# A change to a kernel

A Trainium2 kernel in raw Bass. Each change is traced through the code before it is run; then its result is given, and at the end why.

## The inputs

From the reference program:

~~~python
kernel_name = 'mk_flamingo_gated_d1_seqx_r4_0a0707'
~~~

The reference program's inputs, by name, type and shape:

~~~text
x: float32 [4, 1024, 256]
ctx_768: float32 [4, 154, 192]
mask_BxS2_bk0: bool [4, 154]
g_xattn: float32 [1]
g_ffn: float32 [1]
L0_xattn_W_q: float32 [256, 512]
L0_xattn_W_k: float32 [192, 512]
L0_xattn_W_v: float32 [192, 512]
L0_xattn_W_o: float32 [512, 256]
L0_xattn_b_o: float32 [256]
L0_ffn_gate_w: float32 [32, 256]
L0_ffn_e_bias: float32 [32]
L0_ffn_up_w: float32 [32, 128, 256]
L0_ffn_down_w: float32 [32, 256, 128]
L0_ffn_shared_up_w: float32 [512, 256]
L0_ffn_shared_down_w: float32 [256, 512]
~~~

## The kernel

This version passes the check below. Parts that the changes do not touch are left out, as marked.

~~~python
from contextlib import ExitStack
import concourse.bass as bass
from concourse import mybir
F32 = mybir.dt.float32
BF16 = mybir.dt.bfloat16
I32 = mybir.dt.int32
U32 = mybir.dt.uint32
U8 = mybir.dt.uint8
ALU = mybir.AluOpType
ACT = mybir.ActivationFunctionType
AX_X = mybir.AxisListType.X
P = 128
EPS = 1e-5
BIG = 3.0e38
RSQRT_MAGIC = 1597463007.0
ROUTED_SCALE = 2.5
N_TOK, D = 4096, 256
NB, J = 4, 154
NH, DH, INNER = 8, 64, 512
KC, MC = D // P, INNER // P
NE, NG, GE, TOPG, TOPK = 32, 8, 4, 4, 6
NT = N_TOK // P
TB = 4
NBLK = NT // TB
HJ = NH * J
NCH = -(-HJ // P)
# ... lines 27 to 29 left out
REGION = N_TOK + P
# ... lines 31 to 50 stand in the diff
SEG_END = (12, 20, 28, NT)
DONE = [-(-((TOPK * P * t + NE * (P - 1)) // P) // 2) for t in SEG_END[:-1]]
# ... lines 53 to 56 left out
def flamingo_block(nc, x, ctx_t, mask, g_xattn, g_ffn, w_q, w_k, w_v, w_o, b_o, gate_t, e_bias,
                   w_sh, w_moe, consts, out):
    x_tiles = x.rearrange("(t p) d -> p t d", p=P)
# ... lines 60 to 63 left out
    with ExitStack() as ctx:
        def sb(name, shape, dt):
            return ctx.enter_context(nc.sbuf_tensor(name, shape, dt))
        def sem(name):
            return ctx.enter_context(nc.semaphore(name))
# ... lines 69 to 77 stand in the diff
        down_sh = w_shared[:, 1024:2048].rearrange("p (s n) -> p s n", s=4)
        gate_w = sb("gate_w", [P, KC, NE], F32)
        cst = sb("cst", [P, C_ALL], F32)
        ident = cst[:, C_EYE:C_EYE + P]
        iota_e = cst[:, C_IOTA:C_IOTA + NE]
# ... lines 83 to 89 stand in the diff
        gates = sb("gates", [P, 2], F32)
        tanh_g = sb("tanh_g", [P, 2], F32)
        tri_bf = sb("tri_bf", [P, P], BF16)
        ones_bf = sb("ones_bf", [P, P], BF16)
        pad_row = sb("pad_row", [P, ROW], F32)
        st1 = sb("st1", [P, 4, 6], F32)
        mv1 = sb("mv1", [P, NT, 2], F32)
        rstd1 = sb("rstd1", [P, NT], F32)
# ... lines 98 to 102 left out
        x_n1 = sb("x_n1", [P, 2, D], F32)
        x1t = sb("x1t", [P, KC, P], F32)
        x_n2 = sb("x_n2", [P, 8, ROW], F32)
        mid = sb("mid", [P, 12 * ROW + 2 * 1024], F32)
# ... lines 107 to 110 left out
        h_shared = [h_late, h_odd] * 3 + [h_late, h_late]
# ... lines 112 to 118 stand in the diff
        h_t = att[:, 1536:2048].rearrange("p (r n) -> p r n", r=2)
        x2t = [a.rearrange("p (c n) -> p c n", c=KC) for a in (
# ... lines 121 to 124 left out
        parts_sb = [a.rearrange("p (k d) -> p k d", k=TOPK) for a in (
            big[:, TAIL:TAIL + TOPK * D], big[:, TAIL + TOPK * D:TAIL + 2 * TOPK * D],
            x_n2[:, :, :].rearrange("p t d -> p (t d)")[:, 0:TOPK * D])]
# ... lines 128 to 144 stand in the diff
        sel = sb("sel", [P, TB, NE], BF16)
        run = sb("run", [P, (NSEG + 1) * NE], BF16)
# ... lines 147 to 157 stand in the diff
        pair_w = sb("pair_w", [P, 4, 4, 2], F32)
# ... lines 159 to 180 stand in the diff
        s_const = sem("constants_loaded")
        s_mrow = sem("mask_row_loaded")
        s_sh = sem("shared_weights_loaded")
        s_we = [sem(f"expert_weights_loaded_{i}") for i in range(3)]
        s_clr = sem("buffers_cleared")
# ... lines 186 to 192 stand in the diff
        s_xn1 = sem("normed_1")
# ... lines 194 to 201 left out
        s_rs = sem("sum_inverted")
# ... lines 203 to 208 stand in the diff
        s_x2p = sem("normed_2_t_psum")
# ... lines 210 to 215 left out
        s_dn2 = sem("late_shared_out_psum")
# ... lines 217 to 222 stand in the diff
        s_slot = sem("slots_ready")
# ... lines 224 to 228 left out
        s_tab = sem("tile_table_psum")
        s_end = sem("expert_ends_ready")
        s_row = sem("tile_table_ready")
# ... lines 232 to 244 left out
        s_pl2 = [sem(f"late_parts_loaded_{i}") for i in range(N_LAST)]
# ... lines 246 to 288 stand in the diff
                sp.load(regs[q % 4], end_i[0:1, 4 * q:4 * q + 4])
                for j in range(4):
                    at = sp.snap(regs[q % 4][j], min_val=0, max_val=DUMMY)
                    sp.dma_start(rows[bass.ds(at, P), :], pad_row[:]).then_inc(s_zf, 16)
# ... lines 293 to 314 left out
            for i in range(4):
                sp.wait_ge(s_ys[i], 32 * (N_PAIRS // 4))
            for i in range(N_LAST):
                sp.dma_start(sums[:, i, :, :].rearrange("p k d -> p (k d)"), part_tiles[NT - N_LAST + i]).then_inc(s_pl2[i], 16)
            for t in range(PART_LOAD[100], NT - N_LAST):
                store(t)
# ... lines 321 to 341 stand in the diff
                nc.gpsimd.tensor_tensor(p3, p3, rsum[:, T % 2, :].unsqueeze(2).broadcast_to([P, NH, J]),
                                        ALU.mult).then_inc(s_pn, 1)
# ... lines 344 to 362 left out
        def _(act):
# ... lines 364 to 380 left out
            for g, (kind, b, n) in enumerate(groups):
                if g % 2:
                    continue
                bank = RING_BANKS[g % 7]
                act.wait_ge(s_mp, g + 1)
                if g == FIRST_Q + 1:
# ... lines 387 to 406 stand in the diff
                    act.wait_ge(s_ptp, 3 * T - 6)
# ... lines 408 to 412 left out
# ... lines 413 to 421 stand in the diff
                    act.wait_ge(s_dn, 2 * (i - 1))
                h = h_shared[i][:, s, :]
                A.activation(h, ps[:, s, :], ACT.Relu).then_inc(s_relu, 1)
# ... lines 425 to 436 left out
            def save_x2t(b, j):
                act.wait_ge(s_x2p, 2 * b + j + 1)
                if b == NBLK - 1:
                    act.wait_ge(s_av, NT)
                A.activation(x2t[b][:, :, 256 * j:256 * j + 256].rearrange("p c (t n) -> p c t n", t=2),
                             ps[:, 5 - j, :].rearrange("p (t c n) -> p c t n", t=2, c=KC), ACT.Copy).then_inc(s_x2t, 1)
# ... lines 443 to 458 stand in the diff
# ... lines 459 to 465 left out
# ... lines 466 to 471 stand in the diff
# ... lines 472 to 527 left out
        def _(dve):
# ... lines 529 to 547 left out
            V.tensor_scalar(mask_bf[:].rearrange("p b j -> p (b j)"), mask_u8, -1.0, BIG / DH, ALU.add, ALU.mult).then_inc(s_mask, 1)
# ... lines 549 to 571 stand in the diff
                    continue
                bank = RING_BANKS[g % 7]
                dve.wait_ge(s_mp, g + 1)
# ... lines 575 to 599 stand in the diff
                V.tensor_reduce(nmax[:, T % 2, h:h + n], ps[:, q, 0:n * J].rearrange("p (a j) -> p a j", a=n),
                                op=ALU.max, axis=AX_X, negate=True).then_inc(s_max, 1)
            def invert(T):
                dve.wait_ge(s_exp, 3 * T + 3)
# ... lines 604 to 609 stand in the diff
                dve.drain()
                V.bn_aggr(mv2[:, T % (2 * TB), :], st2[:])
            def norm_out(b):
# ... lines 613 to 619 stand in the diff
                    T = TB * b + i
                    V.tensor_scalar(normed(T)[:, 0:D], x_all[:, T, :], mv[:, i, 0:1], rstd2[:, i:i + 1],
                                    ALU.subtract, ALU.mult).then_inc(s_xn2, 1)
            def add_shared(i, h):
                dve.wait_ge(s_dn, 2 * i + h + 1)
                x2 = x_all[:, TB * i + 2 * h:TB * i + 2 * h + 2, :].rearrange("p t d -> p (t d)")
                V.scalar_tensor_tensor(x2, ps[:, 6 + h, :], tanh_g[:, 1:2], x2, ALU.mult, ALU.add).then_inc(s_acc, 1)
            def add_late(t):
                dve.wait_ge(s_dn2, t - TB * GAP + 1)
                V.scalar_tensor_tensor(x_all[:, t, :], ps[:, 5, t % 2 * D:(t % 2 + 1) * D], tanh_g[:, 1:2], x_all[:, t, :],
# ... lines 630 to 637 stand in the diff
                V.tensor_tensor(biased[:], score[:], bias_e[:].unsqueeze(1).broadcast_to([P, TB, NE]), ALU.add)
# ... lines 639 to 645 left out
# ... lines 646 to 694 stand in the diff
                V.tensor_scalar(total[:], total[:], 1e-20, None, ALU.add)
                dve.drain()
                V.reciprocal(total[:], total[:])
# ... lines 698 to 726 stand in the diff
                    norm_in(T + 2)
# ... lines 728 to 736 stand in the diff
                    router_groups((T - 8) // 4)
                if T % 4 == 1 and T >= 9:
# ... lines 739 to 758 stand in the diff
            dve.drain()
            V.tensor_copy(tiles_c, tiles_i)
# ... lines 761 to 785 stand in the diff
            def pick_rows(q):
                for p in (2 * q, 2 * q + 1):
                    dve.wait_ge(s_ld[p % 6], 32 * (p // 6 + 1))
# ... lines 789 to 795 stand in the diff
                V.tensor_tensor(pick[:], r[:, :, R_W:R_W + 2 * TOPK].rearrange("p a (c k) -> p a c k", c=2),
# ... lines 797 to 853 left out
        def _(pe):
# ... lines 855 to 873 left out
            for g, (kind, b, n) in enumerate(groups):
# ... lines 875 to 901 stand in the diff
            pe.wait_ge(s_mv, saved(1, len(groups) - 1))
# ... lines 903 to 937 left out
            def probs_t(T, g):
# ... lines 939 to 945 left out
                else:
                    pe.wait_ge(s_pt, 3 * T + 1)
                for c in range(4 * g, min(4 * g + 4, NCH)):
# ... lines 949 to 964 stand in the diff
                if j == 1:
                    pe.wait_ge(s_pt, 3 * min(TB * b + 6, NT))
                elif b >= 1:
                    pe.wait_ge(s_rkr, b)
                for i in range(2):
                    T = TB * b + 2 * j + i
                    for c in range(KC):
                        ins = nc.tensor.transpose(ps[:, 5 - j, i * 256 + c * P:i * 256 + (c + 1) * P],
                                                  normed(T)[:, c * P:(c + 1) * P], ident)
# ... lines 974 to 984 stand in the diff
                    pe.wait_ge(s_slot, b)
# ... lines 986 to 992 left out
            def up(i, s):
                if i == 0 and s == 0:
                    pe.wait_ge(s_sh, 16)
                    pe.wait_ge(s_exp, 3 * NT)
                if i == 0 and s == 3:
                    pe.wait_ge(s_pt, 3 * NT)
                if s == 0:
                    pe.wait_ge(s_x2t, 2 * i + 2)
                if i >= 1:
                    pe.wait_ge(s_relu, 4 * i + s - 3)
                for c in range(KC):
                    ins = M(ps[:, s, :], up_sh[:, c, s, :], x2t[i][:, c, :], start=c == 0, stop=c == KC - 1)
                ins.then_inc(s_up, 1)
# ... lines 1006 to 1024 left out
            def down_late(t):
# ... lines 1026 to 1029 left out
                for s in range(4):
# ... lines 1031 to 1055 stand in the diff
                    normed_2_t((T - 7) // 4, 0)
# ... lines 1057 to 1063 stand in the diff
            up(1, 1)
# ... lines 1065 to 1070 stand in the diff
            ranks(7)
            down(1)
            pe.wait_ge(s_slot, NBLK)
# ... lines 1074 to 1079 left out
            M(ps[:, 4, 384:512], cum_tri, tiles_f, start=True, stop=True, skip_group_check=True).then_inc(s_cum, 1)
# ... lines 1081 to 1087 stand in the diff
            for s in range(4):
# ... lines 1089 to 1166 left out
def kernel(x, ctx_768, mask_BxS2_bk0, g_xattn, g_ffn, L0_xattn_W_q, L0_xattn_W_k, L0_xattn_W_v, L0_xattn_W_o,
# ... lines 1168 to 1183 left out
    up, down = np.asarray(L0_ffn_up_w), np.asarray(L0_ffn_down_w)
# ... lines 1185 to 1187 left out
    sdn = np.asarray(L0_ffn_shared_down_w).reshape(D, 4, P).transpose(2, 1, 0).reshape(P, -1)
# ... lines 1189 to 1195 stand in the diff
    consts[:, C_EXP] = np.arange(P) % NE
# ... lines 1197 to 1222 left out
~~~

## The check

Each version is built for the chip and then run in the instruction-level simulator with its race detector on. The run must end, and the outputs must be finite and agree with the reference within bounds. A version can fail by a data race, a semaphore race, a deadlock, NaN or inf, wrong values, a read of memory that it has not written, or a refusal by the build. The simulator fills memory that was never written with NaN and refuses most reads of bytes that still belong to an earlier tile.

## Change 1, to the kernel above

~~~diff
--- before.py
+++ after.py
@@ -31,20 +31,24 @@
 N_TILES = 224
 N_PAIRS = N_TILES // 2
 DUMMY = NE * REGION
-WIN = P + 2 * J + P
-U_SIZE, K_SIZE = NCH * D, MC * NB * J
-K_AT = NB * U_SIZE
-Q_AT = K_AT + K_SIZE
-PROB_AT = Q_AT + MC * P
+WIN = P + J + P
+CHUNK_HEADS = [tuple(h for h in range(NH) if h * J < (c + 1) * P and (h + 1) * J > c * P) for c in range(NCH)]
+CHUNK_AT = [DH * sum(len(CHUNK_HEADS[i]) for i in range(c)) for c in range(NCH + 1)]
+V_GROUPS = ((0, 4), (4, 8), (8, 10))
+V_SIZE = CHUNK_AT[NCH]
+V_AT = NT * D
+K_AT = V_AT + NB * V_SIZE
+PROB_AT = K_AT + MC * NB * J
+Q_AT = PROB_AT + NCH * P
+ATT_AT = Q_AT + MC * P
 TAIL = NE * 512
 RING_BANKS = (0, 1, 2, 3, 4, 5, 7)
-FIRST_Q = 31
-EARLY_1 = 10
-AV = [(m, c) for m in range(MC) for c in range(NCH) if c * P < (2 * m + 2) * J and (c + 1) * P > 2 * m * J]
+FIRST_Q = 15
+HEAD_ORDER = ((0, 0), (1, 1), (0, 1), (1, 2), (2, 2), (3, 3), (2, 3), (3, 4), (4, 4), (5, 6), (4, 5), (5, 7), (4, 6),
+              (6, 7), (7, 8), (6, 8), (7, 9))
 C_EYE, C_IOTA, C_BASE, C_TRI, C_CUM, C_TILE, C_EXP, C_SEG, C_PAD, C_DST = 0, 128, 160, 192, 320, 448, 672, 673, 674, 675
 C_ALL = C_DST + TB * TOPK
 R_ID, R_W, R_TO, R_BASE, ROW = D, D + TOPK, D + 2 * TOPK, D + 3 * TOPK, D + 3 * TOPK + 2
-EARLY_2 = 15
 GAP = 7
 NSEG = 4
 ROW_0 = DUMMY - TOPK * N_TOK
@@ -69,9 +73,11 @@
         ps = ctx.enter_context(nc.psum_tensor("ps", [P, 8, 512], F32))
         x_all = sb("x_all", [P, NT, D], F32)
         big = sb("big", [P, TAIL + 4 * TB * P + TB * ROW + 560], F32)
-        maps_u = [big[:, b * U_SIZE:(b + 1) * U_SIZE].rearrange("p (c n) -> p c n", c=NCH) for b in range(NB)]
-        k_all = big[:, K_AT:Q_AT].rearrange("p (m n) -> p m n", m=MC)
-        q_t = big[:, Q_AT:PROB_AT].rearrange("p (m n) -> p m n", m=MC)
+        x_in = big[:, 0:V_AT].rearrange("p (t d) -> p t d", t=NT)
+        v_all = [big[:, V_AT + b * V_SIZE:V_AT + (b + 1) * V_SIZE] for b in range(NB)]
+        k_all = big[:, K_AT:PROB_AT].rearrange("p (m n) -> p m n", m=MC)
+        q_t = big[:, Q_AT:ATT_AT].rearrange("p (m n) -> p m n", m=MC)
+        att_t = big[:, ATT_AT:ATT_AT + INNER]
         w_exp = big[:, 0:TAIL].rearrange("p (e n) -> p e n", e=NE)
         w_shared = sb("w_shared", [P, 2048], F32)
         up_sh = w_shared[:, 0:1024].rearrange("p (c s n) -> p c s n", c=KC, s=4)
@@ -83,7 +89,7 @@
         base_e = cst[:, C_BASE:C_BASE + NE]
         cum_tri = cst[:, C_CUM:C_CUM + P]
         iota_t = cst[:, C_TILE:C_TILE + N_TILES]
-        exp_p = cst[:, C_EXP:C_EXP + 1]
+        exp_p = cst[:, C_EXP:C_EXP + 2]
         seg_0 = cst[:, C_SEG:C_SEG + 1]
         bias_e = sb("bias_e", [P, NE], F32)
         bias_o = sb("bias_o", [P, D], F32)
@@ -112,7 +118,8 @@
         x_n2b = big[:, TAIL + 4 * TB * P:TAIL + 4 * TB * P + TB * ROW].rearrange("p (t d) -> p t d", t=TB)
         hid_0 = hid[:, 0, :, :].rearrange("p s n -> p (s n)")
         att = sb("att", [P, 3 * NCH * P], F32)
-        prob = [att[:, 0:NCH * P], att[:, NCH * P:2 * NCH * P], big[:, PROB_AT:PROB_AT + NCH * P]]
+        prob = [att[:, 0:NCH * P], att[:, NCH * P:2 * NCH * P], big[:, PROB_AT:Q_AT]]
+        x_n2c = att[:, 0:TB * ROW].rearrange("p (t d) -> p t d", t=TB)
         prob_t = att[:, 2 * NCH * P:3 * NCH * P]
         xt = att[:, 0:1024].rearrange("p (r n) -> p r n", r=2)
         h_tok = att[:, 1024:1536].rearrange("p (r n) -> p r n", r=2)
@@ -128,17 +135,17 @@
         nmax = sb("nmax", [P, 2, NH], F32)
         esum = sb("esum", [P, 2, NH], F32)
         rsum = sb("rsum", [P, 2, NH], F32)
-        exp_l = sb("exp_l", [P, TB, NE], F32)
+        exp_t = sb("exp_t", [P, P], F32)
         score = sb("score", [P, TB, NE], F32)
         biased = sb("biased", [P, TB, NE], F32)
         mx = sb("mx", [P, TB, 16], F32)
         mn = sb("mn", [P, TB, 16], F32)
         grp = sb("grp", [P, 4, TB, NG], F32)
         best = sb("best", [P, TB, 8], F32)
-        best_i = sb("best_i", [P, TB, 8], U32)
-        best_f = sb("best_f", [P, TB, 8], F32)
-        hot_g = sb("hot_g", [P, TB, TOPG, NG], F32)
-        masked = sb("masked", [P, TB, NE], F32)
+        group_2 = sb("group_2", [P, TB, 12], F32)
+        group_r = sb("group_r", [P, TB, 12], F32)
+        masked = sb("masked", [P, TB, NE + 2], F32)
+        masked_r = sb("masked_r", [P, TB, NE + 2], F32)
         hot = sb("hot", [P, TB, TOPK, NE], F32)
         picked = sb("picked", [P, TB, TOPK, NE], F32)
         mask_u8 = picked[:, :, :, :].rearrange("p t k e -> p (t k e)")[:, 0:NB * J // 4].bitcast(U8)
@@ -147,11 +154,10 @@
         live = run[:, NSEG * NE:(NSEG + 1) * NE]
         run_d = sb("run_d", [P, NE], F32)
         total = sb("total", [P, TB], F32)
-        slot_e = sb("slot_e", [P, TB, NE], F32)
-        slot_f = sb("slot_f", [P, TB, TOPK], F32)
+        key = sb("key", [P, TB, NE], F32)
         slots = sb("slots", [P, NT, TOPK], U32)
         weight = sb("weight", [P, TB, TOPK], F32)
-        exp_b = sb("exp_b", [P, N_TILES], F32)
+        tile_key = sb("tile_key", [P, N_TILES], F32)
         to_spill = sb("to_spill", [P, 4], F32)
         is_e = sb("is_e", [P, 4, TOPK], F32)
         pick = sb("pick", [P, 4, 2, TOPK], F32)
@@ -159,22 +165,20 @@
         place = sb("place", [P, 4, 4], U32)
         tiles_i = x_n1[:, 0, :].bitcast(I32)
         tiles_f = x_n1[:, 0, 0:P]
-        row_0 = x_n1[0:1, 0, 0:N_TILES]
         spill = x_n1[:, 1, 0:N_TILES]
         tiles_c = x1t[:, :, :].rearrange("p c n -> p (c n)")
         inside = tiles_c[:, 0:N_TILES]
         skip_m = sb("skip_m", [P, P], F32)
-        exp_m = sb("exp_m", [P, P], F32)
         cum = sb("cum", [P, 1], F32)
         excl = sb("excl", [P, 1], F32)
+        skip = sb("skip", [P, 1], F32)[:]
         row_i = sb("row_i", [1, N_TILES], I32)
         exp_i = sb("exp_i", [1, N_TILES], I32)
         end_i = sb("end_i", [1, NE], I32)
         flat = hid[:, :, :, :].rearrange("p a s n -> p (a s n)")
         wk, wv, wq, wo = [flat[:, i * 1024:(i + 1) * 1024].rearrange("p (c n) -> p c n", c=n)
                           for i, n in enumerate((2, 2, KC, MC))]
-        ctx_s = prob_t[:, 0:2 * NB * J].rearrange("p (c n) -> p c n", c=2)
-        v_pad = mid[:, 0:2 * MC * WIN].rearrange("p (b m w) -> p b m w", b=2, m=MC)
+        ctx_w = mid[:, 0:2 * NB * WIN].rearrange("p (c b w) -> p c b w", c=2, b=NB)
         s_x = [sem(f"x_loaded_{i}") for i in range(4)]
         s_wk = sem("key_value_weights_loaded")
         s_wq = sem("query_output_weights_loaded")
@@ -186,7 +190,8 @@
         s_ready = sem("constants_ready")
         s_tanh = sem("tanh_ready")
         s_mask = sem("mask_row_ready")
-        s_mfix = sem("maps_completed")
+        s_wos = sem("output_weights_scaled")
+        s_xb = sem("output_bias_added")
         s_mp = sem("map_psum")
         s_ma = sem("map_saved_by_act")
         s_mv = sem("map_saved_by_dve")
@@ -203,6 +208,8 @@
         s_pn = sem("prob_ready")
         s_ptp = sem("prob_t_psum")
         s_pt = sem("prob_t")
+        s_hp = sem("heads_out_t_psum")
+        s_at = sem("heads_out_t")
         s_av = sem("attn_out_psum")
         s_x1 = sem("residual_ready")
         s_xn2 = sem("normed_2")
@@ -217,6 +224,7 @@
         s_acc2 = sem("late_shared_added")
         s_lg = sem("logits_psum")
         s_le = sem("logits_exp")
+        s_lt = sem("logits_exp_t_psum")
         s_sel = sem("selection_ready")
         s_rk = sem("rank_psum")
         s_rkr = sem("rank_taken")
@@ -246,43 +254,40 @@
         s_pp = sem("parts_psum")
         s_fin = sem("tile_finished")
         s_st = sem("output_stored")
-        norm_sets = [x_n2[:, 0:TB, :], x_n2[:, TB:2 * TB, :], x_n2b]
+        norm_sets = [x_n2[:, 0:TB, :], x_n2[:, TB:2 * TB, :], x_n2b, x_n2c]
+        def normed_blk(b):
+            return norm_sets[b % 3 if b < NBLK - 1 else 3]
         def normed(t):
-            return norm_sets[t // TB % 3][:, t % TB, :]
-        def normed_blk(b):
-            return norm_sets[b % 3]
+            return normed_blk(t // TB)[:, t % TB, :]
         block = ctx.enter_context(nc.Block())
         def map_groups():
             for b in range(0, NB, 2):
-                for kind in "kv":
-                    for m in range(MC):
-                        yield kind, b // 2, m
+                for m in range(MC):
+                    yield "k", b // 2, m
                 for i in range(2):
-                    for n in range(5):
-                        yield "u", b + i, n
+                    for n in range(len(V_GROUPS)):
+                        yield "v", b + i, n
         groups = list(map_groups())
-        first_of = {}
-        last_of = {}
-        for g, (kind, b, n) in enumerate(groups):
-            first_of.setdefault((kind, b), g)
-            last_of[kind, b] = g
         def saved(eng, g):
             return (g + 2) // 2 if eng == 0 else (g + 1) // 2
         @block.sync
         def _(sp):
-            for dst, src in ((wk, w_k), (ctx_s, ctx_t), (wv, w_v)):
+            for dst, src in ((wk, w_k), (ctx_w[:, :, :, P:P + J], ctx_t.rearrange("p c (b j) -> p c b j", b=NB)), (wv, w_v)):
                 sp.dma_start(dst, src).then_inc(s_wk, 16)
             for dst, src in ((wq, w_q), (wo, w_o)):
                 sp.dma_start(dst, src).then_inc(s_wq, 16)
             for i in range(4):
-                sp.dma_start(x_all[:, 8 * i:8 * i + 8, :], x_tiles[:, 8 * i:8 * i + 8, :]).then_inc(s_x[i], 16)
+                sp.dma_start(x_in[:, 8 * i:8 * i + 8, :], x_tiles[:, 8 * i:8 * i + 8, :]).then_inc(s_x[i], 16)
             sp.dma_start(w_shared[:], w_sh).then_inc(s_sh, 16)
             sp.wait_ge(s_ready, 1)
             sp.dma_start(rows[DUMMY:DUMMY + NE * P, :].rearrange("(t p) d -> p t d", p=P),
                          pad_row[:].unsqueeze(1).broadcast_to([P, NE, ROW])).then_inc(s_zf, 16)
-            for i, (a, b, tiles) in enumerate(((0, EARLY_1, 16), (EARLY_1, EARLY_2, 24), (EARLY_2, NE, 32))):
-                sp.wait_ge(s_av, tiles)
-                sp.dma_start(w_exp[:, a:b, :], w_moe[:, a:b, :]).then_inc(s_we[i], 16)
+            sp.wait_ge(s_xb, 4)
+            for i in range(2):
+                sp.wait_ge(s_xn1, NT // 2 * (i + 1))
+                sp.dma_start(w_exp[:, 8 * i:8 * i + 8, :], w_moe[:, 8 * i:8 * i + 8, :]).then_inc(s_we[i], 16)
+            sp.wait_ge(s_av, NT)
+            sp.dma_start(w_exp[:, 16:NE, :], w_moe[:, 16:NE, :]).then_inc(s_we[2], 16)
             sp.wait_ge(s_end, 1)
             regs = [[sp.alloc_register(f"sp_row_{i}_{j}") for j in range(4)] for i in range(4)]
             for q in range(NE // 4):
@@ -321,21 +326,23 @@
             sp.wait_ge(s_st, 16 * NT)
         @block.gpsimd
         def _(pool):
-            nc.gpsimd.memset(v_pad[:, :, :, :], 0.0)
+            for c in range(2):
+                nc.gpsimd.memset(ctx_w[:, c, :, 0:P], 0.0)
+                nc.gpsimd.memset(ctx_w[:, c, :, P + J:WIN], 0.0)
             for r in range(3):
                 nc.gpsimd.memset(prob[r][:, HJ:NCH * P], 0.0)
             nc.gpsimd.memset(pad_row[:], 0.0)
             for r in range(3):
                 nc.gpsimd.memset(norm_sets[r][:, :, R_BASE:ROW], 0.0)
-            nc.gpsimd.memset(skip_m[:], 0.0)
             nc.gpsimd.memset(run[:], 0.0)
+            nc.gpsimd.memset(group_2[:, :, NG:12], -BIG)
+            nc.gpsimd.memset(masked[:, :, NE:NE + 2], -BIG)
             nc.gpsimd.memset(ones_bf[:], 1.0).then_inc(s_clr, 1)
             pool.wait_ge(s_ready, 1)
-            for b in range(NB):
-                pool.wait_ge((s_ma, s_mv)[first_of["u", b] % 2], saved(first_of["u", b] % 2, first_of["u", b]))
-                nc.gpsimd.tensor_tensor(maps_u[b][:, 0, :], maps_u[b][:, 0, :], bias_o[:], ALU.add)
-                nc.gpsimd.tensor_tensor(maps_u[b][0:J - P, 1, :], maps_u[b][0:J - P, 1, :], bias_o[0:J - P, :],
-                                        ALU.add).then_inc(s_mfix, 1)
+            for i in range(4):
+                pool.wait_ge(s_x[i], 16)
+                nc.gpsimd.tensor_tensor(x_all[:, 8 * i:8 * i + 8, :], x_in[:, 8 * i:8 * i + 8, :],
+                                        bias_o[:].unsqueeze(1).broadcast_to([P, 8, D]), ALU.add).then_inc(s_xb, 1)
             def normalise(T):
                 pool.wait_ge(s_rs, T + 1)
                 p3 = prob[T % 3][:, 0:HJ].rearrange("p (h j) -> p h j", h=NH)
@@ -387,20 +394,15 @@
                     save_x1t(0)
                 if g == FIRST_Q + 3:
                     save_q(0)
+                if g == 8:
+                    act.wait_ge(s_wq, 32)
+                    A.activation(wo, wo, ACT.Copy, scale=tanh_g[:, 0:1]).then_inc(s_wos, 1)
                 if kind == "k":
                     A.activation(k_all[:, n, 2 * b * J:2 * (b + 1) * J], ps[:, bank, 0:2 * J], ACT.Copy,
                                  scale=DH ** -0.5).then_inc(s_ma, 1)
-                elif kind == "u":
-                    A.activation(maps_u[b][:, 2 * n:2 * n + 2, :].rearrange("p c n -> p (c n)"), ps[:, bank, :],
-                                 ACT.Copy, scale=tanh_g[:, 0:1]).then_inc(s_ma, 1)
                 else:
-                    if b == 1:
-                        act.wait_ge(s_mp, last_of["u", 1] + 1)
-                    for i in range(2):
-                        r = slice(i * DH, (i + 1) * DH)
-                        src = ps[r, bank, 0:2 * J].rearrange("p (b j) -> p b j", b=2)
-                        ins = A.activation(v_pad[r, :, n, P + i * J:P + (i + 1) * J], src, ACT.Copy)
-                    ins.then_inc(s_ma, 1)
+                    at, end = [CHUNK_AT[c] for c in V_GROUPS[n]]
+                    A.activation(v_all[b][:, at:end], ps[:, bank, 0:end - at], ACT.Copy).then_inc(s_ma, 1)
             def exps(T, q):
                 act.wait_ge(s_max, 3 * T + q + 1)
                 if q == 0 and T >= 3:
@@ -413,9 +415,12 @@
             def save_prob_t(T, g):
                 act.wait_ge(s_ptp, 3 * T + g + 1)
                 if g == 0 and T >= 1:
-                    act.wait_ge(s_av, T)
+                    act.wait_ge(s_hp, T)
                 n = 256 if g == 2 else 512
                 A.activation(prob_t[:, 512 * g:512 * g + n], ps[:, 3 + g % 2, 0:n], ACT.Copy).then_inc(s_pt, 1)
+            def save_heads(T):
+                act.wait_ge(s_hp, T + 1)
+                A.activation(att_t, ps[:, 7, :], ACT.Copy).then_inc(s_at, 1)
             def hidden(i, s):
                 act.wait_ge(s_up, 4 * i + s + 1)
                 if s == 0 and i >= 2:
@@ -443,16 +448,18 @@
             def logits_exp(b):
                 act.wait_ge(s_lg, b + 1)
                 if b >= 1:
-                    act.wait_ge(s_sel, b)
-                A.activation(exp_l[:, :, :].rearrange("p t e -> p (t e)"), ps[:, 5, 0:P], ACT.Exp, scale=-1.0).then_inc(s_le, 1)
-            for T in range(NT + 2):
+                    act.wait_ge(s_lt, b)
+                A.activation(exp_t[:], ps[:, 5, 0:P], ACT.Exp, scale=-1.0).then_inc(s_le, 1)
+            for T in range(NT + 3):
+                if T >= 3:
+                    save_heads(T - 3)
                 if T + 1 < NT:
                     save_x1t(T + 1)
-                if T >= 2:
+                if 2 <= T < NT + 2:
                     save_prob_t(T - 2, 0)
                 if T < NT:
                     exps(T, 0)
-                if T >= 2:
+                if 2 <= T < NT + 2:
                     save_prob_t(T - 2, 1)
                     save_prob_t(T - 2, 2)
                 if T < NT:
@@ -466,6 +473,7 @@
                 if T % 4 == 3 and T >= 7:
                     save_x2t((T - 7) // 4, 0)
                     save_x2t((T - 7) // 4, 1)
+            act.wait_ge(s_av, NT)
             for s in range(4):
                 hidden(0, s)
             save_x2t(7, 0)
@@ -549,23 +557,22 @@
             V.tensor_copy(tri_bf[:], cst[:, C_TRI:C_TRI + P])
             V.tensor_scalar(bias_o[:], bias_o[:], tanh_g[:, 0:1], None, ALU.mult)
             dve.wait_ge(s_clr, 1)
-            V.memset(pad_row[:, R_BASE:R_BASE + 1], 1.0)
-            V.tensor_copy(exp_m[:], exp_p.broadcast_to([P, P])).then_inc(s_ready, 1)
+            V.memset(pad_row[:, R_BASE:R_BASE + 1], 1.0).then_inc(s_ready, 1)
             def stats(t):
                 dve.wait_ge(s_x[t // 8], 16)
                 for i in range(2):
-                    V.bn_stats(st1[:, t % 4 + i, :], x_all[:, t + i, :])
+                    V.bn_stats(st1[:, t % 4 + i, :], x_in[:, t + i, :])
                 dve.drain()
                 for i in range(2):
                     V.bn_aggr(mv1[:, t + i, :], st1[:, t % 4 + i, :])
-            def norm_in_scale(t):
-                dve.drain()
-                n = slice(t, t + NT // 2)
+            def norm_in_scale(a, b):
+                dve.drain()
+                n = slice(a, b)
                 newton(mv1[:, n, 1], rstd1[:, n], nwt[:, 0, n], nwt[:, 1, n], nwt[:, 2, n])
             def norm_in(T):
                 if T >= 2:
                     dve.wait_ge(s_x1p, T - 1)
-                V.tensor_scalar(x_n1[:, T % 2, :], x_all[:, T, :], mv1[:, T, 0:1], rstd1[:, T:T + 1],
+                V.tensor_scalar(x_n1[:, T % 2, :], x_in[:, T, :], mv1[:, T, 0:1], rstd1[:, T:T + 1],
                                 ALU.subtract, ALU.mult).then_inc(s_xn1, 1)
             for g, (kind, b, n) in enumerate(groups):
                 if g % 2 == 0:
@@ -575,25 +582,15 @@
                 if kind == "k":
                     V.tensor_scalar(k_all[:, n, 2 * b * J:2 * (b + 1) * J], ps[:, bank, 0:2 * J], DH ** -0.5, None,
                                     ALU.mult).then_inc(s_mv, 1)
-                elif kind == "u":
-                    V.tensor_scalar(maps_u[b][:, 2 * n:2 * n + 2, :].rearrange("p c n -> p (c n)"), ps[:, bank, :],
-                                    tanh_g[:, 0:1], None, ALU.mult).then_inc(s_mv, 1)
                 else:
-                    if b == 1:
-                        dve.wait_ge(s_mp, last_of["u", 1] + 1)
-                    for i in range(2):
-                        r = slice(i * DH, (i + 1) * DH)
-                        src = ps[r, bank, 0:2 * J].rearrange("p (b j) -> p b j", b=2)
-                        ins = V.tensor_copy(v_pad[r, :, n, P + i * J:P + (i + 1) * J], src)
-                    ins.then_inc(s_mv, 1)
-                if g >= 7:
-                    stats(g - 7)
-                if g == 21:
-                    norm_in_scale(0)
+                    at, end = [CHUNK_AT[c] for c in V_GROUPS[n]]
+                    V.tensor_copy(v_all[b][:, at:end], ps[:, bank, 0:end - at]).then_inc(s_mv, 1)
+                if g == 7:
+                    for t in range(0, 8, 2):
+                        stats(t)
+                    norm_in_scale(0, 8)
                     norm_in(0)
                     norm_in(1)
-            stats(NT - 2)
-            norm_in_scale(NT // 2)
             def maxima(T, q):
                 dve.wait_ge(s_sc, 3 * T + q + 1)
                 h, n = BANK_0[q], BANK_H[q]
@@ -604,6 +601,7 @@
                 V.reciprocal(rsum[:, T % 2, :], esum[:, T % 2, :]).then_inc(s_rs, 1)
             def residual(T):
                 dve.wait_ge(s_av, T + 1)
+                dve.wait_ge(s_xb, T // 8 + 1)
                 V.tensor_tensor(x_all[:, T, :], ps[:, 7, 0:D], x_all[:, T, :], ALU.add).then_inc(s_x1, 1)
                 dve.drain()
                 V.bn_stats(st2[:], x_all[:, T, :])
@@ -613,7 +611,7 @@
                 dve.drain()
                 mv = mv2[:, b % 2 * TB:(b % 2 + 1) * TB, :]
                 newton(mv[:, :, 1], rstd2[:], nwt[:, 0, 0:TB], nwt[:, 1, 0:TB], nwt[:, 2, 0:TB])
-                if b >= 3:
+                if 3 <= b < NBLK - 1:
                     dve.wait_ge(s_x2p, 2 * (b - 2))
                     dve.wait_ge(s_sca[b % 3], 16 * 24 * (b // 3))
                 for i in range(TB):
@@ -630,8 +628,8 @@
                                        ALU.mult, ALU.add).then_inc(s_acc2, 1)
             first, other, low, chosen = [grp[:, i, :, :] for i in range(4)]
             def router_groups(b):
-                dve.wait_ge(s_le, b + 1)
-                V.tensor_scalar(score[:], exp_l[:], 1.0, None, ALU.add)
+                dve.wait_ge(s_lt, b + 1)
+                V.tensor_scalar(score[:].rearrange("p t e -> p (t e)"), ps[:, 5, 0:P], 1.0, None, ALU.add)
                 dve.drain()
                 V.reciprocal(score[:], score[:])
                 dve.drain()
@@ -646,49 +644,62 @@
                 dve.drain()
                 V.tensor_tensor(other, other, low, ALU.max)
                 dve.drain()
-                V.tensor_tensor(first, first, other, ALU.add)
-                dve.drain()
+                V.tensor_tensor(group_2[:, :, 0:NG], first, other, ALU.add)
+                dve.drain()
+            def router_select(b):
                 for i in range(TB):
-                    V.max(best[:, i, :], first[:, i, :])
+                    V.max(best[:, i, :], group_2[:, i, :])
+                dve.drain()
+                V.memset(best[:, :, TOPG:8], -BIG)
                 dve.drain()
                 for i in range(TB):
-                    V.max_index(best_i[:, i, :], best[:, i, :], first[:, i, :])
-                dve.drain()
-                V.tensor_copy(best_f[:], best_i[:])
-                dve.drain()
-                V.tensor_tensor(hot_g[:], iota_e[:, 0:NG].unsqueeze(1).unsqueeze(1).broadcast_to([P, TB, TOPG, NG]),
-                                best_f[:, :, 0:TOPG].unsqueeze(3).broadcast_to([P, TB, TOPG, NG]), ALU.is_equal)
-                dve.drain()
-                V.tensor_reduce(chosen, hot_g[:].rearrange("p t k g -> p t g k"), op=ALU.max, axis=AX_X)
-                dve.drain()
-                V.tensor_tensor(masked[:].rearrange("p t (g e) -> p t g e", g=NG),
+                    V.match_replace(group_r[:, i, :], best[:, i, :], group_2[:, i, :], -2.0)
+                dve.drain()
+                V.tensor_tensor(chosen, group_r[:, :, 0:NG], group_2[:, :, 0:NG], ALU.not_equal)
+                dve.drain()
+                V.tensor_tensor(masked[:, :, 0:NE].rearrange("p t (g e) -> p t g e", g=NG),
                                 biased[:].rearrange("p t (g e) -> p t g e", g=NG),
                                 chosen.unsqueeze(3).broadcast_to([P, TB, NG, GE]), ALU.mult)
                 dve.drain()
-                V.tensor_scalar(masked[:], masked[:], 0.0, None, ALU.add)
-                dve.drain()
-            def router_select(b):
+                V.tensor_scalar(masked[:, :, 0:NE], masked[:, :, 0:NE], 0.0, None, ALU.add)
+                dve.drain()
                 for i in range(TB):
                     V.max(best[:, i, :], masked[:, i, :])
                 dve.drain()
+                V.memset(best[:, :, TOPK:8], -BIG)
+                dve.drain()
                 for i in range(TB):
-                    V.max_index(best_i[:, i, :], best[:, i, :], masked[:, i, :])
-                dve.drain()
-                V.tensor_copy(best_f[:], best_i[:])
-                dve.drain()
-                V.tensor_tensor(hot[:], iota_e.unsqueeze(1).unsqueeze(1).broadcast_to([P, TB, TOPK, NE]),
-                                best_f[:, :, 0:TOPK].unsqueeze(3).broadcast_to([P, TB, TOPK, NE]), ALU.is_equal)
-                dve.drain()
-                V.tensor_copy(normed_blk(b)[:, :, R_ID:R_ID + TOPK], best_f[:, :, 0:TOPK])
-                V.tensor_reduce(sel[:], hot[:].rearrange("p t k e -> p t e k"), op=ALU.max, axis=AX_X).then_inc(s_sel, 1)
+                    V.match_replace(masked_r[:, i, :], best[:, i, :], masked[:, i, :], 2.0 * BIG)
+                dve.drain()
+                V.tensor_tensor(sel[:], masked_r[:, :, 0:NE], masked[:, :, 0:NE], ALU.not_equal).then_inc(s_sel, 1)
+            def router_slots(b):
+                dve.wait_ge(s_rk, b + 1)
+                V.tensor_tensor(key[:], ps[:, 5, 0:P].rearrange("p (t e) -> p t e", t=TB),
+                                base_e.unsqueeze(1).broadcast_to([P, TB, NE]), ALU.add).then_inc(s_rkr, 1)
+                V.tensor_reduce(run_d[:], sel[:].rearrange("p t e -> p e t"), op=ALU.add, axis=AX_X)
+                dve.drain()
+                V.tensor_tensor(key[:], key[:], sel[:], ALU.mult)
+                V.tensor_tensor(live, live, run_d[:], ALU.add)
+                dve.drain()
+                for i in range(TB):
+                    V.max(best[:, i, :], key[:, i, :])
+                dve.drain()
+                V.tensor_copy(normed_blk(b)[:, :, R_ID:R_ID + TOPK], best[:, :, 0:TOPK])
+                V.tensor_scalar(slots[:, TB * b:TB * b + TB, :], best[:, :, 0:TOPK], -1.0, None, ALU.add)
+                if TB * (b + 1) in SEG_END[:-1]:
+                    seg = SEG_END.index(TB * (b + 1)) + 1
+                    V.tensor_copy(run[:, seg * NE:(seg + 1) * NE], live)
+                V.tensor_tensor(hot[:], key[:].unsqueeze(2).broadcast_to([P, TB, TOPK, NE]),
+                                best[:, :, 0:TOPK].unsqueeze(3).broadcast_to([P, TB, TOPK, NE]), ALU.is_equal)
+                dve.drain()
+                V.tensor_tensor(picked[:], hot[:], score[:].unsqueeze(2).broadcast_to([P, TB, TOPK, NE]), ALU.mult)
+                dve.drain()
             def router_weights(b):
                 r = normed_blk(b)
                 w = weight[:]
+                V.tensor_reduce(w, picked[:], op=ALU.add, axis=AX_X)
                 V.tensor_scalar(r[:, :, R_TO:R_TO + TOPK], cst[:, C_DST:C_DST + TB * TOPK].rearrange("p (t k) -> p t k", t=TB),
                                 float(TB * b * P * TOPK), None, ALU.add)
-                V.tensor_tensor(picked[:], hot[:], score[:].unsqueeze(2).broadcast_to([P, TB, TOPK, NE]), ALU.mult)
-                dve.drain()
-                V.tensor_reduce(w, picked[:], op=ALU.add, axis=AX_X)
                 dve.drain()
                 V.tensor_reduce(total[:], w, op=ALU.add, axis=AX_X)
                 dve.drain()
@@ -698,29 +709,9 @@
                 dve.drain()
                 V.tensor_scalar(total[:], total[:], tanh_g[:, 1:2], ROUTED_SCALE, ALU.mult, ALU.mult)
                 dve.drain()
-                V.tensor_tensor(r[:, :, R_W:R_W + TOPK], w, total[:].unsqueeze(2).broadcast_to([P, TB, TOPK]), ALU.mult)
-                dve.drain()
-            def rank_taken(b):
-                dve.wait_ge(s_rk, b + 1)
-                V.tensor_tensor(slot_e[:], ps[:, 5, 0:P].rearrange("p (t e) -> p t e", t=TB),
-                                base_e.unsqueeze(1).broadcast_to([P, TB, NE]), ALU.add).then_inc(s_rkr, 1)
-            def router_slots(b):
-                V.tensor_reduce(run_d[:], sel[:].rearrange("p t e -> p e t"), op=ALU.add, axis=AX_X)
-                dve.drain()
-                V.tensor_tensor(live, live, run_d[:], ALU.add)
-                V.tensor_tensor(picked[:], hot[:], slot_e[:].unsqueeze(2).broadcast_to([P, TB, TOPK, NE]), ALU.mult)
-                dve.drain()
-                if TB * (b + 1) in SEG_END[:-1]:
-                    seg = SEG_END.index(TB * (b + 1)) + 1
-                    V.tensor_copy(run[:, seg * NE:(seg + 1) * NE], live)
-                V.tensor_reduce(slot_f[:], picked[:], op=ALU.add, axis=AX_X)
-                dve.drain()
-                V.tensor_copy(slots[:, TB * b:TB * b + TB, :], slot_f[:]).then_inc(s_slot, 1)
-            for T in range(NT + 2):
-                if T >= 3:
-                    residual(T - 3)
-                if T % 4 == 2 and T >= 10:
-                    rank_taken((T - 10) // 4)
+                V.tensor_tensor(r[:, :, R_W:R_W + TOPK], w, total[:].unsqueeze(2).broadcast_to([P, TB, TOPK]),
+                                ALU.mult).then_inc(s_slot, 1)
+            for T in range(NT + 3):
                 if T < NT:
                     maxima(T, 0)
                 if T + 2 < NT:
@@ -728,9 +719,18 @@
                 if T < NT:
                     maxima(T, 1)
                     maxima(T, 2)
+                if T < 6:
+                    stats(8 + 4 * T)
+                    stats(10 + 4 * T)
+                if T == 2:
+                    norm_in_scale(8, 20)
+                if T == 5:
+                    norm_in_scale(20, NT)
+                if T >= 3:
+                    residual(T - 3)
                 if T % 4 == 2 and T >= 10:
+                    router_slots((T - 10) // 4)
                     router_weights((T - 10) // 4)
-                    router_slots((T - 10) // 4)
                 if T % 4 == 3 and T >= 7:
                     norm_out((T - 7) // 4)
                 if T % 4 == 0 and T >= 8:
@@ -739,20 +739,16 @@
                     router_select((T - 9) // 4)
                 if T < NT:
                     invert(T)
-            residual(NT - 1)
-            rank_taken(6)
+            V.memset(x_n2c[:, :, R_BASE:ROW], 0.0)
             norm_out(7)
-            router_weights(6)
-            router_slots(6)
             router_groups(7)
             router_select(7)
             add_shared(0, 0)
             add_shared(0, 1)
+            router_slots(7)
             router_weights(7)
-            rank_taken(7)
-            router_slots(7)
             dve.wait_ge(s_cnt, 1)
-            V.tensor_tensor(end_i[:], ps[0:1, 4, 256:256 + NE], base_e[0:1, :], ALU.add).then_inc(s_end, 1)
+            V.scalar_tensor_tensor(end_i[:], ps[0:1, 4, 256:256 + NE], -1.0, base_e[0:1, :], ALU.add, ALU.add).then_inc(s_end, 1)
             V.tensor_scalar(tiles_i, ps[:, 4, 0:256], float(P - 1), None, ALU.add)
             dve.drain()
             V.tensor_scalar(tiles_i, tiles_i, 7, None, ALU.logical_shift_right)
@@ -761,25 +757,25 @@
             dve.drain()
             V.tensor_tensor(tiles_f, tiles_c[:, 0:P], tiles_c[:, P:2 * P], ALU.subtract).then_inc(s_til, 1)
             V.tensor_scalar(spill, iota_t, float(P), cst[:, C_PAD:C_PAD + 1], ALU.mult, ALU.add)
+            dve.drain()
+            V.tensor_scalar(tile_key[:], spill, float(ROW_0 + 1 - TOPK * N_TOK), None, ALU.add)
             add_shared(1, 0)
             add_shared(1, 1)
             dve.wait_ge(s_cum, 1)
             V.tensor_copy(cum[:], ps[:, 4, 384:385])
             dve.drain()
             V.tensor_tensor(excl[:], cum[:], tiles_f[:, 0:1], ALU.subtract)
-            V.tensor_tensor(skip_m[:, 0:1], tiles_c[:, 0:1], cum[:], ALU.subtract)
+            V.tensor_tensor(skip, tiles_c[:, 0:1], cum[:], ALU.subtract)
             dve.drain()
-            V.tensor_scalar(skip_m[:, 0:1], skip_m[:, 0:1], float(P), seg_0, ALU.mult, ALU.add)
+            V.tensor_scalar(skip_m[:], skip.broadcast_to([P, P]), float(P), seg_0, ALU.mult, ALU.add)
             V.tensor_scalar(inside, iota_t, excl[:], None, ALU.is_ge)
             dve.drain()
             V.scalar_tensor_tensor(inside, iota_t, cum[:], inside, ALU.is_lt, ALU.mult).then_inc(s_pst, 1)
-            V.tensor_scalar(row_0, iota_t[0:1, :], float(P), float(ROW_0), ALU.mult, ALU.add)
+            dve.wait_ge(s_tab, 1)
+            V.tensor_tensor(tile_key[:], tile_key[:], ps[:, 5, 0:N_TILES], ALU.add)
+            V.tensor_copy(exp_i[:], ps[0:1, 5, 256:256 + N_TILES])
             dve.drain()
-            dve.wait_ge(s_tab, 1)
-            V.tensor_copy(exp_b[:], ps[:, 5, 256:256 + N_TILES])
-            V.tensor_tensor(row_i[:], row_0, ps[0:1, 5, 0:N_TILES], ALU.add)
-            dve.drain()
-            V.tensor_copy(exp_i[:], exp_b[0:1, :]).then_inc(s_row, 1)
+            V.tensor_scalar(row_i[:], tile_key[0:1, :], -1.0, None, ALU.add).then_inc(s_row, 1)
             for i in range(2, GAP):
                 add_shared(i, 0)
                 add_shared(i, 1)
@@ -789,7 +785,7 @@
                     if q >= 4:
                         dve.wait_ge(s_ys[p % 4], 32 * ((p - 8) // 4 + 1))
                 r = ring[:, 2 * q % 6:2 * q % 6 + 2, :, :].rearrange("p a j d -> p (a j) d")
-                V.tensor_tensor(is_e[:], r[:, :, R_ID:R_ID + TOPK], exp_b[:, 4 * q:4 * q + 4].unsqueeze(2).broadcast_to([P, 4, TOPK]),
+                V.tensor_tensor(is_e[:], r[:, :, R_ID:R_ID + TOPK], tile_key[:, 4 * q:4 * q + 4].unsqueeze(2).broadcast_to([P, 4, TOPK]),
                                 ALU.is_equal)
                 V.tensor_tensor(to_spill[:], r[:, :, R_BASE], spill[:, 4 * q:4 * q + 4], ALU.mult)
                 dve.drain()
@@ -875,27 +871,24 @@
                 bank = RING_BANKS[g % 7]
                 if g >= 7:
                     pe.wait_ge((s_ma, s_mv)[(g - 7) % 2], saved((g - 7) % 2, g - 7))
-                if kind in "kv":
-                    w = wk if kind == "k" else wv
+                if kind == "k":
                     for c in range(2):
-                        ins = M(ps[:, bank, 0:2 * J], w[:, c, n * P:(n + 1) * P], ctx_s[:, c, 2 * b * J:2 * (b + 1) * J],
+                        ins = M(ps[:, bank, 0:2 * J], wk[:, c, n * P:(n + 1) * P], ctx_w[:, c, 2 * b:2 * b + 2, P:P + J],
                                 start=c == 0, stop=c == 1)
                 else:
-                    if g == first_of["u", 0]:
-                        pe.wait_ge(s_wq, 32)
-                    if n == 0:
-                        pe.wait_ge(s_ma, saved(0, last_of["v", b // 2]))
-                        pe.wait_ge(s_mv, saved(1, last_of["v", b // 2]))
-                    for c in (2 * n, 2 * n + 1):
-                        pairs = [m for m, ch in AV if ch == c]
-                        for m in pairs:
-                            at = P + c * P - 2 * m * J
-                            ins = M(ps[:, bank, c % 2 * D:(c % 2 + 1) * D], v_pad[:, b % 2, m, at:at + P], wo[:, m, :],
-                                    start=m == pairs[0], stop=m == pairs[-1], skip_group_check=True)
+                    base = CHUNK_AT[V_GROUPS[n][0]]
+                    for ch in range(*V_GROUPS[n]):
+                        for i, h in enumerate(CHUNK_HEADS[ch]):
+                            at = CHUNK_AT[ch] - base + i * DH
+                            win = P + ch * P - h * J
+                            for c in range(2):
+                                ins = M(ps[:, bank, at:at + DH], ctx_w[:, c, b, win:win + P], wv[:, c, h * DH:(h + 1) * DH],
+                                        start=c == 0, stop=c == 1, skip_group_check=True)
                 ins.then_inc(s_mp, 1)
                 if g == FIRST_Q:
                     normed_1_t(0)
                 if g == FIRST_Q + 2:
+                    pe.wait_ge(s_wq, 32)
                     queries(0)
             normed_1_t(1)
             pe.wait_ge(s_ma, saved(0, len(groups) - 1))
@@ -949,16 +942,25 @@
                     ins = nc.tensor.transpose(ps[:, (3, 4, 3)[g], c % 4 * P:(c % 4 + 1) * P],
                                               prob[T % 3][:, c * P:(c + 1) * P], ident)
                 ins.then_inc(s_ptp, 1)
-            def attn_out(T):
+            def heads_out(T):
                 b = T // (NT // NB)
-                if T % (NT // NB) == 0:
-                    pe.wait_ge(s_mfix, b + 1)
                 if T >= 1:
                     pe.wait_ge(s_x1, T)
-                for c in range(NCH):
-                    if c % 4 == 0:
-                        pe.wait_ge(s_pt, 3 * T + c // 4 + 1)
-                    ins = M(ps[:, 7, 0:D], prob_t[:, c * P:(c + 1) * P], maps_u[b][:, c, :], start=c == 0, stop=c == NCH - 1)
+                for i, (h, c) in enumerate(HEAD_ORDER):
+                    if i in (0, 7, 13):
+                        pe.wait_ge(s_pt, 3 * T + (0, 7, 13).index(i) + 1)
+                    at = CHUNK_AT[c] + CHUNK_HEADS[c].index(h) * DH
+                    ins = M(ps[h % 2 * DH:(h % 2 + 1) * DH, 7, h // 2 * P:(h // 2 + 1) * P], v_all[b][:, at:at + DH],
+                            prob_t[:, c * P:(c + 1) * P], start=c * P <= h * J, stop=(c + 1) * P >= (h + 1) * J,
+                            skip_group_check=True)
+                ins.then_inc(s_hp, 1)
+            def attn_out(T):
+                pe.wait_ge(s_at, T + 1)
+                if T == 0:
+                    pe.wait_ge(s_wos, 1)
+                for m in range(MC):
+                    ins = M(ps[:, 7, 0:D], att_t[:, m * P:(m + 1) * P], wo[:, m, :], start=m == 0, stop=m == MC - 1,
+                            skip_group_check=True)
                 ins.then_inc(s_av, 1)
             def normed_2_t(b, j):
                 pe.wait_ge(s_xn2, TB * b + 2 * j + 2)
@@ -974,11 +976,14 @@
                 ins.then_inc(s_x2p, 1)
             def logits(b):
                 pe.wait_ge(s_x2t, 2 * b + 2)
-                for i in range(TB):
-                    for c in range(KC):
-                        ins = M(ps[:, 5, i * NE:(i + 1) * NE], x2t[b][:, c, i * P:(i + 1) * P], gate_w[:, c, :],
+                for c in range(KC):
+                    for i in range(TB):
+                        ins = M(ps[i * NE:(i + 1) * NE, 5, 0:P], gate_w[:, c, :], x2t[b][:, c, i * P:(i + 1) * P],
                                 start=c == 0, stop=c == KC - 1, skip_group_check=True)
                 ins.then_inc(s_lg, 1)
+            def logits_t(b):
+                pe.wait_ge(s_le, b + 1)
+                nc.tensor.transpose(ps[:, 5, 0:P], exp_t[:], ident).then_inc(s_lt, 1)
             def ranks(b):
                 pe.wait_ge(s_sel, b + 1)
                 if b >= 1:
@@ -1031,25 +1036,31 @@
                     ins = M(ps[:, 5, t % 2 * D:(t % 2 + 1) * D], h_late[:, s, t % TB * P:(t % TB + 1) * P], down_sh[:, s, :],
                             start=s == 0, stop=s == 3, skip_group_check=True)
                 ins.then_inc(s_dn2, 1)
-            for T in range(NT + 2):
+            for T in range(NT + 3):
                 if T < NT:
                     scores_0(T)
                 elif T == NT + 1:
                     for s in range(3):
                         up(0, s)
-                if T >= 2:
+                elif T == NT + 2:
+                    up(0, 3)
+                if 2 <= T < NT + 2:
                     probs_t(T - 2, 0)
                 if T < NT:
                     scores_1(T)
+                if T >= 3:
+                    attn_out(T - 3)
                 if T + 1 < NT:
                     queries(T + 1)
-                if T >= 2:
+                if 2 <= T < NT + 2:
                     probs_t(T - 2, 1)
                     probs_t(T - 2, 2)
                 if T % 4 == 0 and T >= 8:
                     logits((T - 8) // 4)
-                if T >= 2:
-                    attn_out(T - 2)
+                if 2 <= T < NT + 2:
+                    heads_out(T - 2)
+                if T % 4 == 0 and T >= 8:
+                    logits_t((T - 8) // 4)
                 if T + 2 < NT:
                     normed_1_t(T + 2)
                 if T % 4 == 3 and T >= 7:
@@ -1057,7 +1068,6 @@
                     normed_2_t((T - 7) // 4, 1)
                 if T % 4 == 1 and T >= 9:
                     ranks((T - 9) // 4)
-            up(0, 3)
             normed_2_t(7, 0)
             up(1, 0)
             normed_2_t(7, 1)
@@ -1065,6 +1075,7 @@
             logits(7)
             up(1, 2)
             up(1, 3)
+            logits_t(7)
             down(0)
             for s in range(4):
                 up(2, s)
@@ -1081,7 +1092,7 @@
             down(2)
             pe.wait_ge(s_pst, 1)
             M(ps[:, 5, 0:N_TILES], skip_m[:], inside, start=True, stop=True, skip_group_check=True)
-            M(ps[:, 5, 256:256 + N_TILES], exp_m[:], inside, start=True, stop=True, skip_group_check=True).then_inc(s_tab, 1)
+            M(ps[0:2, 5, 256:256 + N_TILES], exp_p, inside, start=True, stop=True, skip_group_check=True).then_inc(s_tab, 1)
             for s in range(4):
                 up(4, s)
             down(3)
@@ -1189,7 +1200,7 @@
     consts = np.zeros((P, C_ALL), f32)
     consts[:, C_EYE:C_EYE + P] = np.eye(P)
     consts[:, C_IOTA:C_IOTA + NE] = np.arange(NE)
-    consts[:, C_BASE:C_BASE + NE] = np.arange(NE) * REGION
+    consts[:, C_BASE:C_BASE + NE] = np.arange(NE) * REGION + 1
     consts[:, C_TRI:C_TRI + P] = np.triu(np.ones((P, P)), 1)
     consts[:, C_CUM:C_CUM + P] = np.triu(np.ones((P, P)))
     consts[:, C_TILE:C_TILE + N_TILES] = np.arange(N_TILES)
~~~

### Trace

1. The hunks in order.
 - Constants: WIN becomes 410; CHUNK_HEADS, CHUNK_AT, V_GROUPS and HEAD_ORDER are new; `big` offsets move; FIRST_Q goes 31 to 15; EARLY_1, EARLY_2 and AV go.
 - Buffers: x_in, v_all, att_t in `big`; x_n2c over `att`; exp_p two columns wide; exp_t, group_2, group_r, masked_r, key, tile_key, ctx_w over `mid`.
 - Semaphores: s_wos, s_xb, s_hp, s_at, s_lt in, s_mfix out.
 - sync: x goes to x_in; expert loads wait on s_xb, s_xn1, s_av.
 - gpsimd: ctx_w edges, group_2 and masked tails cleared; x_all = x_in + bias.
 - ACT: wo scaled at g == 8, v groups saved, save_heads, exp_t, loop to NT + 3.
 - DVE: stats spread out, selection by match_replace, slots by key, tile table by tile_key.
 - PE: v groups, heads_out, attn_out from att_t, transposed logits, table matmul.
 - Host: base + 1.

2. Layout. The head counts per chunk are 1,2,2,2,2,1,2,2,2,1, total 17, so V_SIZE = 1088. V_AT = 8192, K_AT = 12544, PROB_AT = 15008, Q_AT = 16288, ATT_AT = 16800, end 17312. `big` holds 16384 + 2048 + 1104 + 560 = 20096, so it fits. q_t and att_t now reach past TAIL = 16384. Does an x2t buffer share those bytes? Its list is left out; only `if b == NBLK - 1: act.wait_ge(s_av, NT)` shows, so this stays open and no verdict rests on it.

3. Expert loads. w_exp[0:8] covers big[0:4096], x_in tiles 0 to 15; the wait is s_xb 4 and s_xn1 16. Statistics precede norm_in on DVE, and norm_in(15) raises s_xn1 to 16. The second load waits for 32. The third covers 8192 to 16384 (v, k, prob[2], the first 96 of q_t), all read before `sp.wait_ge(s_av, NT)`. Closed.

4. Statistics. The ring's g == 7 covers tiles 0 to 7; T = 0..5 cover 8 to 31. The scale for 8..20 runs at T == 2, for 20..32 at T == 5. norm_in(T + 2) first needs tile 8 at T = 6 and tile 20 at T = 18. Closed.

5. Ring. Twenty groups; FIRST_Q = 15 puts normed_1_t(0) at 15, save_x1t at 16, queries at 17, save_q at 18, matching the even ACT groups. Widths are 448, 448 and 192 floats, inside one bank. Windows: head 0 chunk 1 starts at 256; head 4 chunk 6 at 280 and ends at 408, under 410; head 1 chunk 1 starts at 102. All zero edges come from the pool's memsets.

6. Is PE ordered behind those memsets? The first v group is g = 4, before the ring waits at g >= 7. The initial PE waits are in lines 855 to 873, left out, so a missing s_clr wait cannot be established. A risk, not a finding.

7. heads_out. Even heads write partitions 0 to 63, odd ones 64 to 127, all in bank 7. The Trainium skill's page on PSUM says first_mm clears bits for the whole bank in the written quadrants. The even order is 0:(0,1), 2:(2,3), 4:(4,5,6), 6:(7,8); odd is 1:(1,2), 3:(3,4), 5:(6,7), 7:(8,9). No group opens within another of its half. The waits at indices 0, 7 and 13 precede chunks 0, 4 and 8.

8. Bank 7 and att_t. heads_out(T) waits s_x1 T, after residual(T-1) read the bank; save_heads waits s_hp; attn_out waits s_at T + 1. att_t is overwritten only after s_hp T + 1, which follows attn_out(T-1). At T = 34 PE runs up(0, 3) then attn_out(31), and ACT reaches save_heads(31) in the same trip. Middle trip T = 10: heads_out(8) needs residual(7), which DVE issues after maxima(10), fed by scores already issued. No cycle.

9. Bank 5. logits writes four quadrants with c outermost, each quadrant its own group. ACT reads it (s_le), logits_t overwrites it, DVE reads it after s_lt, ranks waits s_sel, and the next normed_2_t waits s_rkr. exp_t is guarded by `act.wait_ge(s_lt, b)`. For block 7 PE issues up(1,2) and up(1,3) before logits_t(7), with no wait on a later PE result visible.

10. x_n2c occupies att[0:1104]. DVE writes it after residual(31), hence after s_av 32 and the last prob reads. Its scatter against later xt writes depends on lines left out.

11. Keys. base + 1 makes selected keys positive; `slots` subtracts one and end_i subtracts one. tile_key adds iota * 128, C_PAD, ROW_0 + 1 - TOPK * N_TOK and the table. If C_PAD is TOPK * N_TOK + p (its line is left out), that is row + p + 1, matching R_ID. The values stay below 2^24. The table's second matmul writes partitions 0 and 1, and only row 0 is read.

12. Group choice. best[4:8] = -BIG matches the four -BIG tails of group_2; the first four values are replaced by -2.0. `group_r` not equal to group_2 gives `chosen`. Finite.

13. Expert choice. best[6:8] = -BIG matches the two tails of masked, written by the pool before s_clr. The call is `V.match_replace(masked_r[:, i, :], best[:, i, :], masked[:, i, :], 2.0 * BIG)`. BIG = 3.0e38, so the immediate is 6.0e38. masked_r is F32, whose largest finite value is about 3.4e38, and the Trainium skill's DVE scalar-operand page says an instruction immediate is fp32. The immediate is therefore +inf.

14. Does the infinity stay harmless? `ALU.not_equal` against masked gives 1 at the six places and at the tails, which sel does not read, so sel would be right. But masked_r holds six infinities plus two tail ones in every row of every block, from router_select(0) at T = 9. The name is unguarded by any clamp. An infinity therefore turns up on the way, on every schedule.

15. Weighing. The infinity is certain from printed lines; the s_clr order, x2t overlap and x_n2c scatter are only possible. If an infinite scratch value or immediate is tolerated, the selection is right and the rest traces clean. The forecast is that the run stops on a non-finite value in masked_r.

Verdict before the run: it produces NaN or inf (chance of passing: 42 in 100).

### Result

The version produced NaN or inf.

~~~text
NonfiniteError: masked_r has 3072 nonfinite elements, 18.75%
~~~

## Trying a fix

Steps 13 and 14 found this fault: the replacement in `masked_r` overflows fp32. The 3072 elements are 128 partitions x `TB` 4 x `TOPK` 6, and 18.75% is 6 of the `NE` 32 columns, without the tails. A finite value unequal to every score must replace it.

~~~diff
--- before.py
+++ after.py
@@ -670,5 +670,5 @@
                 dve.drain()
                 for i in range(TB):
-                    V.match_replace(masked_r[:, i, :], best[:, i, :], masked[:, i, :], 2.0 * BIG)
+                    V.match_replace(masked_r[:, i, :], best[:, i, :], masked[:, i, :], BIG)
                 dve.drain()
                 V.tensor_tensor(sel[:], masked_r[:, :, 0:NE], masked[:, :, 0:NE], ALU.not_equal).then_inc(s_sel, 1)
~~~

`BIG` is 3.0e38, below the fp32 limit of about 3.4e38, and differs from the small biased scores, the zeros and the `-BIG` tails. `ALU.not_equal` therefore still marks exactly six experts, and no count or space changes. The group replacement -2.0 is finite already. The remaining risk is a fault hidden so far: the order behind `s_clr`, the `x_n2c` overlay on `att`, or the tile table, each resting partly on left-out lines. Chance of passing: 74 in 100.

The patched version passed the check.

The run confirms that a finite replacement in `masked_r` cures the fault; the patched version was not run on a chip. It adds no wait and gives up no part of the change. That `BIG` differs from every biased score rests on the size of `e_bias`, which no printed line gives; the pass bears it out for these inputs. The group replacement -2.0 stays as it was, and the pass does not show that a group sum could never equal it.

## Why change 1 failed

The Trainium skill's page on DVE scalar operands says that an instruction immediate is fp32, so `2.0 * BIG`, 6.0e38, becomes infinity, and the simulator refuses it in `masked_r`. To pass this check a sentinel has to be finite in fp32 as well as different from the data. Before the change the selection used `V.max_index` and `ALU.is_equal` against `iota_e`, with no sentinel.

On a chip the harm is probably nil: infinity should also differ from each finite score, so `sel` would be the same, and `masked_r` has no other reader among the printed lines. This is not run.

The trace in hindsight. The forecast was right, and step 13's overflow decided it. Step 14 also named the two infinities in the tails, which lie outside the view `masked_r[:, :, 0:NE]` that the message counts. Step 12 closed on "Finite" without asking whether a group sum could equal -2.0; no run shows that it does. Steps 2, 6, 10 and 11 rested in part on left-out lines: the x2t list, PE's first waits, the later xt writes, C_PAD. The failing message does not reach them. The patched version leaves all those lines unchanged and passes, so the simulator objects to none of them, which says nothing about the chip.

To carry over. When a selection is rewritten to use a sentinel built by arithmetic on a large constant, evaluate it against fp32's largest finite value, even where the sentinel only feeds a comparison.
